# A change to a kernel

A Trainium2 kernel in raw Bass. Each change is traced through the code before it is run; then its result is given, and at the end why.

## The inputs

From the reference program:

~~~python
kernel_name = 'mk_prb_d1_jaxref_r4_b132f3'
~~~

The reference program's inputs, by name, type and shape:

~~~text
L0_attn_x: float32 [4, 2048, 256]
L0_attn_Wq: float32 [256, 1024]
L0_attn_bq: float32 [1024]
L0_attn_Wk: float32 [256, 1024]
L0_attn_bk: float32 [1024]
L0_attn_Wv: float32 [256, 1024]
L0_attn_bv: float32 [1024]
L0_attn_Wo: float32 [1024, 256]
L0_attn_bo: float32 [256]
L0_ffn_Wq: float32 [256, 256]
L0_ffn_routers: float32 [255, 256]
L0_ffn_leaf_keys: float32 [256, 256]
L0_ffn_leaf_values: float32 [256, 256]
L0_ffn_Wout_w: float32 [256, 256]
L0_ffn_Wout_b: float32 [256]
~~~

## The kernel

This version passes the check below.

~~~python
from contextlib import ExitStack
import concourse.bass as bass
from concourse import mybir
ALU = mybir.AluOpType
ACT = mybir.ActivationFunctionType
F32 = mybir.dt.float32
F32R = mybir.dt.float32r
P = 128
HEADS, D = 16, 64
PAIRS = HEADS // 2
TOK = 512
CH = TOK // P
CHUNKS = TOK // D
AUG = D + 1
HALF = PAIRS // 2
EPS_ATTN = 1e-6
EPS_NORM = 1e-5
W0, W1, S0, S1, O0, O1 = range(6)
def unit_fills(g, p, blocks):
    n = g * PAIRS + p
    ahead = divmod(n + 2, PAIRS) if n + 2 < blocks * PAIRS else None
    more = g + 1 < blocks
    fills = []
    if ahead:
        fills += [(("K", ahead[1], ahead[0]), W0), (("Q", ahead[1], ahead[0]), W1)]
    fills.append((("oT", p, g), O0))
    if p == 0:
        fills += [(("V1", 0, g), S0), (("V1", 1, g), S1)]
    if p == 1:
        fills += [(("V1", 2, g), S0)]
    if p == 2:
        fills += [(("V1", 3, g), S0)]
        if more:
            fills += [(("xT", 0, g + 1), S1), (("xT", 1, g + 1), O1)]
    if p in (3, 4):
        fills += [(("leaf", p - 3, g), S0)]
        if more:
            fills += [(("V0", p - 3, g + 1), S1)]
    if p in (5, 6) and more:
        fills += [(("V0", p - 3, g + 1), S0), (("gate", p - 5, g + 1), S1)]
    if p == 7:
        fills += [(("y", 0, g), S0), (("y", 1, g), S1)]
    if ahead:
        fills.append((("kT", ahead[1], ahead[0]), W0))
    return fills
FIRST = [(("xT", 0, 0), W0), (("xT", 1, 0), W1), (("V0", 0, 0), O1), (("V0", 1, 0), W0), (("tree", 0, 0), W1),
         (("V0", 2, 0), O1), (("K", 0, 0), W0), (("V0", 3, 0), O1), (("Q", 0, 0), W1), (("tree", 1, 0), O0),
         (("gate", 0, 0), S0), (("gate", 1, 0), S1), (("kT", 0, 0), W0), (("K", 1, 0), W0), (("Q", 1, 0), W1),
         (("kT", 1, 0), W0)]
def attention_and_tree_layer(nc, x, Wq, bq, Wk, bk, Wv, bv, Wo, bo,
                             tree_Wq, routers, leaf_keys, leaf_values, Wout_w, Wout_b, out):
    batches, seq, hid = x.shape
    KT_ = hid // P
    PER_BATCH = seq // TOK
    BLOCKS = batches * PER_BATCH
    UNITS = BLOCKS * PAIRS
    inner = HEADS * D
    leaves = leaf_values.shape[0]
    nodes = routers.shape[0]
    depth = leaves.bit_length() - 1
    LT = leaves // P
    LEVEL_STEPS = 2 * depth + 1
    assert KT_ == 2 and LT == 2 and nodes == leaves - 1 and Wq.shape[1] == inner
    x_rows = x.rearrange("b (t c p) d -> (b t) p c d", c=CH, p=P)
    out_rows = out.rearrange("b (t c p) d -> (b t) p c d", c=CH, p=P)
    bank_of, count_of, uses = {}, {}, [0] * 6
    uses_before = {}
    def enter(fills):
        for name, bank in fills:
            uses[bank] += 1
            bank_of[name], count_of[name] = bank, uses[bank]
    enter(FIRST)
    for n in range(UNITS):
        uses_before[n] = list(uses)
        enter(unit_fills(n // PAIRS, n % PAIRS, BLOCKS))
    def is_first(n):
        return (n // PAIRS) % PER_BATCH == 0
    def is_last(n):
        return (n // PAIRS) % PER_BATCH == PER_BATCH - 1
    sums_after, total = {}, 0
    for n in range(UNITS):
        total += CHUNKS - (1 if is_last(n) else 0)
        sums_after[n] = total
    sums_after[-1] = 0
    with ExitStack() as ctx:
        def sb(name, shape, dt=F32):
            return ctx.enter_context(nc.sbuf_tensor(name, shape, dt))
        def sem(name):
            return ctx.enter_context(nc.semaphore(name))
        wq = sb("wq", [P, 2, KT_, inner], F32R)
        wk = sb("wk", [P, 2, KT_, inner], F32R)
        wv = sb("wv", [P, 2, KT_, inner], F32R)
        wo = sb("wo", [P, 2, PAIRS, hid], F32R)
        route = sb("route", [P, 2, KT_, leaves], F32R)
        tree_w = sb("tree_w", [P, 2, LT, hid], F32R)
        ident = sb("ident", [P, P])
        bias_rows = sb("bias_rows", [2 * PAIRS, P])
        neg_bias = sb("neg_bias", [P, 2 * PAIRS])
        bias_one = sb("bias_one", [P, 2 * PAIRS])
        bv_all = sb("bv_all", [P, inner])
        y_bias = sb("y_bias", [P, 2, hid])
        minus_half = sb("minus_half", [P, CH])
        x_in = sb("x_in", [P, 2, CH, hid])
        y_buf = sb("y_buf", [P, CH, hid])
        xn = sb("xn", [P, CH, hid])
        stats = sb("stats", [P, CH, 6])
        mean_var = sb("mean_var", [P, CH, 2])
        rstd = sb("rstd", [P, CH])
        xnT = sb("xnT", [P, 2, 2, KT_, TOK], F32R)
        v_aug = sb("v_aug", [P, 2, CH, 2 * HALF * AUG])
        ffn_tok = sb("ffn_tok", [P, CH * leaves * 2 + CH * leaves // 2])
        gate = ffn_tok[:, 0:CH * leaves].rearrange("p (c n) -> p c n", c=CH)
        leaf_even = ffn_tok[:, CH * leaves:2 * CH * leaves].rearrange("p (c n) -> p c n", c=CH)
        leaf_odd = ffn_tok[:, 2 * CH * leaves:].rearrange("p (c n) -> p c n", c=CH)
        leafT = sb("leafT", [P, 2, LT, TOK], F32R)
        kT = sb("kT", [P, 2, TOK])
        qT = sb("qT", [P, 2, TOK])
        ex = sb("ex", [P, 2, TOK])
        k_tok = sb("k_tok", [P, CH, P])
        aT = sb("aT", [P, 2, 2, CH, D])
        snaps = sb("snaps", [P, CHUNKS - 1, AUG])
        state = sb("state", [P, 2, PAIRS, AUG])
        o_tok = sb("o_tok", [P, 2, CH // 2, P])
        den = sb("den", [P, 2, CH])
        rden = sb("rden", [P, 2, CH])
        with nc.sbuf_tensor("stage", [P, 4, KT_ * inner], F32) as stage:
            pass
        oT = sb("oT", [P, 2, PAIRS, TOK], F32R)
        def weight_halves(weights, staged, tiles, source):
            staged = staged.rearrange("p (t n) -> p t n", t=tiles)
            source = source.rearrange("(t p) n -> p t n", p=P)
            if tiles == KT_:
                at = [(slice(None), slice(None), slice(i * inner // 2, (i + 1) * inner // 2)) for i in range(2)]
            else:
                at = [(slice(None), slice(i * tiles // 2, (i + 1) * tiles // 2), slice(None)) for i in range(2)]
            return [(source[a], staged[a], weights[:, 0][a], weights[:, 1][a]) for a in at]
        halves = {}
        for j, (name, weights, tiles, source) in enumerate((("wv", wv, KT_, Wv), ("wk", wk, KT_, Wk),
                                                            ("wq", wq, KT_, Wq), ("wo", wo, PAIRS, Wo))):
            for i, parts in enumerate(weight_halves(weights, stage[:, j], tiles, source)):
                halves[f"{name}{i}"] = parts
        HI_ORDER = ["wv0", "wv1", "wk0", "wk1", "wq0", "wq1", "wo0", "wo1"]
        LO_VECTOR = ["wv0", "wk0", "wq0", "wo0", "wo1"]
        LO_POOL = ["wv1", "wk1", "wq1"]
        small = [ffn_tok[:, i * 2 * hid:(i + 1) * 2 * hid].rearrange("p (t n) -> p t n", t=2) for i in range(4)]
        routers_in, tree_wq_in, leaf_in, wout_in = small
        tree_cols = [xn[:, 0:2].rearrange("p c n -> p (c n)"), xn[:, 2:4].rearrange("p c n -> p (c n)"),
                     k_tok[:, :, :].rearrange("p c n -> p (c n)")]
        leafvT, woutT, routersT = [t.rearrange("p (t n) -> p t n", t=2) for t in tree_cols]
        def banks(name):
            return ctx.enter_context(nc.psum_tensor(name, [P, 2, 512], F32))
        w_pair, s_pair, o_pair, kv_pair = banks("w_pair"), banks("s_pair"), banks("o_pair"), banks("kv_pair")
        bank_at = [pair[:, i] for pair in (w_pair, s_pair, o_pair) for i in range(2)]
        def psum_of(name):
            return bank_at[bank_of[name]]
        loaded = {n: sem(f"{n}_loaded") for n in ("wv0", "wv1", "wk0", "wk1", "wq0", "wq1", "wo0", "wo1",
                                                  "small", "bias", "bv", "y_bias")}
        x_loaded = [sem("x0_loaded"), sem("x1_loaded")]
        x_consumed = sem("x_consumed")
        ident_ready = sem("ident_ready")
        consts_ready = sem("consts_ready")
        ones_ready = sem("ones_ready")
        split_hi = sem("split_hi")
        split_lo = sem("split_lo")
        split_lo_pool = sem("split_lo_pool")
        biasT_filled = sem("biasT_filled")
        bias_ready = sem("bias_ready")
        treeT_filled = sem("treeT_filled")
        treeT_ready = sem("treeT_ready")
        route_filled = sem("route_filled")
        route_hi = sem("route_hi")
        route_ready = sem("route_ready")
        pool_step = sem("pool_step")
        stats_step = sem("stats_step")
        moments_ready = sem("moments_ready")
        rstd_ready = sem("rstd_ready")
        xn_ready = sem("xn_ready")
        filled = [sem(f"bank{i}_filled") for i in range(6)]
        drained = [sem(f"bank{i}_drained") for i in range(6)]
        hi_ready = sem("hi_ready")
        relu_ready = sem("relu_ready")
        exp_ready = sem("exp_ready")
        s_filled = sem("s_filled")
        s_copied = sem("s_copied")
        a_masked = sem("a_masked")
        kv_filled = sem("kv_filled")
        sum_ready = sem("sum_ready")
        o_begun = sem("o_begun")
        o_filled = sem("o_filled")
        den_step = sem("den_step")
        o_normed = sem("o_normed")
        oT_hi = sem("oT_hi")
        leaf_step = sem("leaf_step")
        y_stored = sem("y_stored")
        def passes(lhs, rhs):
            return ((lhs(0), rhs(0)), (lhs(0), rhs(1)), (lhs(1), rhs(0)))
        def split_low(eng, name, done):
            _, staged, hi, lo = halves[name]
            eng.wait_ge(split_hi, HI_ORDER.index(name) + 1)
            eng.tensor_tensor(lo, staged, hi.bitcast(F32), ALU.subtract).then_inc(done, 1)
        hi_count, his = {}, 0
        for name in [("xT", 0, 0), ("xT", 1, 0), ("tree", 0, 0), ("tree", 1, 0)] + \
                [f for n in range(UNITS) for f, _ in unit_fills(n // PAIRS, n % PAIRS, BLOCKS) if f[0] in ("xT", "leaf")]:
            his += 1
            hi_count[name] = his
        exp_order = [f for f, _ in FIRST if f[0] in "KQ"] + \
            [f for n in range(UNITS) for f, _ in unit_fills(n // PAIRS, n % PAIRS, BLOCKS) if f[0] in "KQ"]
        exp_count = {f: i + 1 for i, f in enumerate(exp_order)}
        block = ctx.enter_context(nc.Block())
        @block.sync
        def _(sp):
            sp.dma_start(x_in[:, 0], x_rows[0]).then_inc(x_loaded[0], 16)
            for i, b in enumerate((bq, bk)):
                sp.dma_start(bias_rows[i * PAIRS:(i + 1) * PAIRS, :],
                             b.rearrange("(r n) -> r n", n=P)).then_inc(loaded["bias"], 16)
            sp.wait_ge(consts_ready, 1)
            sp.dma_start(routers_in[:, 0], routers[0:P, :]).then_inc(loaded["small"], 16)
            sp.dma_start(routers_in[0:nodes - P, 1], routers[P:nodes, :]).then_inc(loaded["small"], 16)
            for dst, src in ((tree_wq_in, tree_Wq), (leaf_in, leaf_values), (wout_in, Wout_w)):
                sp.dma_start(dst, src.rearrange("(t p) n -> p t n", p=P)).then_inc(loaded["small"], 16)
            def load(name):
                source, staged, _, _ = halves[name]
                sp.dma_start(staged, source).then_inc(loaded[name], 16)
            load("wv0")
            load("wv1")
            sp.dma_start(bv_all[:, :], bv.partition_broadcast(P)).then_inc(loaded["bv"], 16)
            for name in ("wk0", "wk1", "wq0", "wq1"):
                load(name)
            sp.dma_start(x_in[:, 1], x_rows[1]).then_inc(x_loaded[1], 16)
            sp.dma_start(y_bias[:, 0], bo.partition_broadcast(P)).then_inc(loaded["y_bias"], 16)
            sp.dma_start(y_bias[:, 1], Wout_b.partition_broadcast(P)).then_inc(loaded["y_bias"], 16)
            load("wo0")
            load("wo1")
            for g in range(BLOCKS):
                if g + 2 < BLOCKS:
                    sp.wait_ge(x_consumed, g + 1)
                    sp.dma_start(x_in[:, g % 2], x_rows[g + 2]).then_inc(x_loaded[g % 2], 16)
                for i in range(2):
                    name = ("y", i, g)
                    sp.wait_ge(drained[bank_of[name]], count_of[name])
                    sp.dma_start(out_rows[g, :, 2 * i:2 * i + 2, :],
                                 y_buf[:, 2 * i:2 * i + 2, :]).then_inc(y_stored, 16)
            sp.wait_ge(y_stored, 32 * BLOCKS)
        @block.gpsimd
        def _(pool):
            pool.memset(routers_in[:, 1], 0.0).then_inc(consts_ready, 1)
            pool.memset(ident[:, :], 0.0).then_inc(pool_step, 1)
            pool.wait_ge(pool_step, 1)
            pool.affine_select(out=ident[:, :], in_=ident[:, :], compare_op=ALU.not_equal, fill=1.0, base=0,
                               pattern=[[-1, P]], channel_multiplier=1).then_inc(ident_ready, 1)
            pool.memset(minus_half[:, :], -0.5).then_inc(pool_step, 1)
            def ones(half):
                heads = v_aug[:, half].rearrange("p c (h e) -> p c h e", e=AUG)
                pool.memset(heads[:, :, :, D:AUG].rearrange("p c h e -> p c (h e)"), 1.0)\
                    .then_inc(ones_ready, 1)
            def inverse_deviation(g):
                pool.wait_ge(moments_ready, g + 1)
                pool.tensor_scalar(rstd[:, :], mean_var[:, :, 1], EPS_NORM, None, ALU.add).then_inc(rstd_ready, 1)
                pool.wait_ge(rstd_ready, 2 * g + 1)
                pool.tensor_tensor(rstd[:, :], rstd[:, :], minus_half[:, :], ALU.pow).then_inc(rstd_ready, 1)
            pool.wait_ge(pool_step, 2)
            inverse_deviation(0)
            ones(0)
            ones(1)
            for name in LO_POOL:
                split_low(pool, name, split_lo_pool)
            pool.wait_ge(loaded["y_bias"], 32)
            pool.tensor_tensor(y_bias[:, 0], y_bias[:, 0], y_bias[:, 1], ALU.add).then_inc(pool_step, 1)
            pool.wait_ge(pool_step, 3)
            def mask(n):
                pool.wait_ge(s_copied, n + 1)
                for a in range(2):
                    part = aT[a * D:(a + 1) * D, n % 2].rearrange("p h c q -> p (h c) q")
                    pool.affine_select(out=part, in_=part, compare_op=ALU.is_ge, fill=0.0, base=0,
                                       pattern=[[0, 2 * CH], [1, D]], channel_multiplier=-1).then_inc(a_masked, 1)
                pool.wait_ge(a_masked, 2 * n + 2)
            def residual(g):
                if g:
                    pool.wait_ge(y_stored, 32 * g)
                pool.wait_ge(x_loaded[g % 2], 16 * (g // 2 + 1))
                pool.tensor_tensor(y_buf[:, :, :], x_in[:, g % 2],
                                   y_bias[:, 0].unsqueeze(1).to_broadcast([P, CH, hid]), ALU.add)\
                    .then_inc(x_consumed, 1)
            def gates(g):
                for i in range(2):
                    name = ("gate", i, g)
                    pool.wait_ge(drained[bank_of[name]], count_of[name])
                pool.tensor_scalar(gate, gate, 0.5, 0.5, ALU.mult, ALU.add).then_inc(leaf_step, 1)
            def level(l, g):
                n = 1 << l
                bufs = (leaf_even, leaf_odd)
                src, dst = bufs[l % 2], bufs[(l + 1) % 2]
                kids = dst[:, :, 0:2 * n].rearrange("p c (n k) -> p c n k", k=2)
                left, right = kids[:, :, :, 0], kids[:, :, :, 1]
                g_l = gate[:, :, n - 1:2 * n - 1]
                pool.wait_ge(leaf_step, g * LEVEL_STEPS + 2 * l + 1)
                if l == 0:
                    pool.tensor_copy(right, g_l).then_inc(leaf_step, 1)
                    pool.tensor_scalar(left, g_l, -1.0, 1.0, ALU.mult, ALU.add).then_inc(leaf_step, 1)
                    return
                pool.tensor_tensor(right, src[:, :, 0:n], g_l, ALU.mult).then_inc(leaf_step, 1)
                pool.wait_ge(leaf_step, g * LEVEL_STEPS + 2 * l + 2)
                pool.tensor_tensor(left, src[:, :, 0:n], right, ALU.subtract).then_inc(leaf_step, 1)
            FIRST_LEVELS = {0: range(0, 5), 1: range(5, 7), 2: range(7, depth)}
            mask(0)
            gates(0)
            pool.wait_ge(leaf_step, 1)
            for n in range(UNITS):
                g, p = divmod(n, PAIRS)
                if n + 1 < UNITS:
                    mask(n + 1)
                if p == 0:
                    if g + 1 < BLOCKS:
                        inverse_deviation(g + 1)
                    residual(g)
                    pool.wait_ge(x_consumed, g + 1)
                if n in FIRST_LEVELS:
                    for l in FIRST_LEVELS[n]:
                        level(l, 0)
                    pool.wait_ge(leaf_step, 2 * FIRST_LEVELS[n][-1] + 3)
                if p == PAIRS - 1 and g + 1 < BLOCKS:
                    gates(g + 1)
                    for l in range(depth):
                        level(l, g + 1)
                    pool.wait_ge(leaf_step, (g + 2) * LEVEL_STEPS)
        @block.scalar
        def _(act):
            def split_high(name):
                _, staged, hi, _ = halves[name]
                act.wait_ge(loaded[name], 16)
                act.activation(hi, staged, ACT.Copy).then_inc(split_hi, 1)
            def high(name, dst, n_cols=TOK):
                act.wait_ge(filled[bank_of[name]], count_of[name])
                act.activation(dst, psum_of(name)[:, 0:n_cols], ACT.Copy).then_inc(hi_ready, 1)
            def exponential(name):
                kind, p, _ = name
                slot = 0 if kind == "K" else 1
                col = p + (PAIRS if kind == "K" else 0)
                act.wait_ge(filled[bank_of[name]], count_of[name])
                act.activation(ex[:, slot], psum_of(name), ACT.Relu, scale=-1.0, bias=neg_bias[:, col:col + 1])\
                   .then_inc(relu_ready, 1)
                act.wait_ge(relu_ready, exp_count[name])
                act.activation(ex[:, slot], ex[:, slot], ACT.Exp, scale=-1.0).then_inc(exp_ready, 1)
            def half_gates(name):
                i = name[1]
                act.wait_ge(filled[bank_of[name]], count_of[name])
                act.activation(gate[:, 2 * i:2 * i + 2, :].rearrange("p c n -> p (c n)"), psum_of(name),
                               ACT.Tanh, scale=0.5).then_inc(drained[bank_of[name]], 1)
            def copy_keys(name):
                act.wait_ge(filled[bank_of[name]], count_of[name])
                act.activation(k_tok[:, :, :].rearrange("p c n -> p (c n)"), psum_of(name), ACT.Copy)\
                   .then_inc(drained[bank_of[name]], 1)
            def high_of_output(name):
                _, p, g = name
                if g == 0 and p == 0:
                    act.wait_ge(split_lo, len(LO_VECTOR))
                    act.wait_ge(split_lo_pool, len(LO_POOL))
                act.wait_ge(filled[bank_of[name]], count_of[name])
                act.activation(oT[:, 0, p], psum_of(name), ACT.Copy).then_inc(oT_hi, 1)
            def copy_scores(n):
                act.wait_ge(s_filled, n + 1)
                act.activation(aT[:, n % 2].rearrange("p h c q -> p h (c q)"), s_pair[:, :, 0:CH * D],
                               ACT.Copy).then_inc(s_copied, 1)
            def copy_tree(i, src, dst):
                act.wait_ge(treeT_filled, i + 1)
                act.activation(dst, src, ACT.Copy).then_inc(treeT_ready, 1)
            copy_tree(0, bank_at[S0], tree_cols[2])
            split_high("wv0")
            for t in range(KT_):
                high(("xT", t, 0), xnT[:, 0, 0, t])
            split_high("wv1")
            act.wait_ge(route_filled, 1)
            act.activation(route[:, 0].rearrange("p t n -> p (t n)"), kv_pair[:, 0], ACT.Copy).then_inc(route_hi, 1)
            copy_tree(1, bank_at[S1], tree_cols[0])
            copy_tree(2, bank_at[O0], tree_cols[1])
            split_high("wk0")
            split_high("wk1")
            high(("tree", 0, 0), tree_w[:, 0, 0], hid)
            split_high("wq0")
            split_high("wq1")
            act.wait_ge(bias_ready, 2)
            exponential(("K", 0, 0))
            exponential(("Q", 0, 0))
            high(("tree", 1, 0), tree_w[:, 0, 1], hid)
            for i in range(2):
                half_gates(("gate", i, 0))
            copy_keys(("kT", 0, 0))
            split_high("wo0")
            exponential(("K", 1, 0))
            copy_scores(0)
            split_high("wo1")
            exponential(("Q", 1, 0))
            copy_keys(("kT", 1, 0))
            for n in range(UNITS):
                if n + 1 < UNITS:
                    copy_scores(n + 1)
                for name, _ in unit_fills(n // PAIRS, n % PAIRS, BLOCKS):
                    kind, i, g = name
                    if kind in "KQ":
                        exponential(name)
                    elif kind == "oT":
                        high_of_output(name)
                    elif kind == "kT":
                        copy_keys(name)
                    elif kind == "xT":
                        high(name, xnT[:, g % 2, 0, i])
                    elif kind == "leaf":
                        high(name, leafT[:, 0, i])
                    elif kind == "gate":
                        half_gates(name)
        @block.vector
        def _(dve):
            def layer_norm(g):
                dve.wait_ge(x_loaded[g % 2], 16 * (g // 2 + 1))
                for c in range(CH):
                    dve.bn_stats(stats[:, c], x_in[:, g % 2, c]).then_inc(stats_step, 1)
                for c in range(CH):
                    dve.wait_ge(stats_step, g * CH + c + 1)
                    last = dve.bn_aggr(mean_var[:, c], stats[:, c])
                last.then_inc(moments_ready, 1)
            def normalise(g):
                dve.wait_ge(moments_ready, g + 1)
                dve.wait_ge(rstd_ready, 2 * g + 2)
                if g == 1:
                    dve.wait_ge(filled[bank_of["tree", 1, 0]], count_of["tree", 1, 0])
                for c in range(CH):
                    last = dve.tensor_scalar(xn[:, c], x_in[:, g % 2, c], mean_var[:, c, 0:1], rstd[:, c:c + 1],
                                             ALU.subtract, ALU.mult)
                last.then_inc(xn_ready, 1)
            def low(name, dst, hi, n_cols=TOK):
                dve.wait_ge(hi_ready, hi_count[name])
                dve.tensor_tensor(dst, psum_of(name)[:, 0:n_cols], hi.bitcast(F32), ALU.subtract)\
                   .then_inc(drained[bank_of[name]], 1)
            def phi(name):
                kind, p, _ = name
                slot, dst = (0, kT) if kind == "K" else (1, qT)
                col = p + (PAIRS if kind == "K" else 0)
                dve.wait_ge(exp_ready, exp_count[name])
                dve.scalar_tensor_tensor(out=dst[:, p % 2], in0=psum_of(name), scalar=bias_one[:, col:col + 1],
                                         in1=ex[:, slot], op0=ALU.add, op1=ALU.max)\
                   .then_inc(drained[bank_of[name]], 1)
            def values(name):
                half, c, _ = int(name[0][1]), name[1], name[2]
                n = 2 * HALF * D
                dst = v_aug[:, half, c].rearrange("p (h e) -> p h e", e=AUG)[:, :, 0:D]
                dve.wait_ge(filled[bank_of[name]], count_of[name])
                dve.tensor_tensor(dst, psum_of(name).rearrange("p (h e) -> p h e", e=D),
                                  bv_all[:, half * n:(half + 1) * n].rearrange("p (h e) -> p h e", e=D), ALU.add)\
                   .then_inc(drained[bank_of[name]], 1)
            def low_of_output(name):
                _, p, g = name
                dve.wait_ge(oT_hi, g * PAIRS + p + 1)
                dve.tensor_tensor(oT[:, 1, p], psum_of(name), oT[:, 0, p].bitcast(F32), ALU.subtract)\
                   .then_inc(drained[bank_of[name]], 1)
            def output(name):
                i = name[1]
                dve.wait_ge(x_consumed, name[2] + 1)
                dve.wait_ge(filled[bank_of[name]], count_of[name])
                dve.tensor_tensor(y_buf[:, 2 * i:2 * i + 2], psum_of(name).rearrange("p (c d) -> p c d", d=hid),
                                  y_buf[:, 2 * i:2 * i + 2], ALU.add)\
                   .then_inc(drained[bank_of[name]], 1)
            def norm(n):
                v = o_pair[:, :, 0:CH * AUG].rearrange("p b (t e) -> p b t e", e=AUG)
                dve.wait_ge(o_filled, n + 1)
                dve.tensor_scalar(den[:, :, :], v[:, :, :, D], EPS_ATTN, None, ALU.add).then_inc(den_step, 1)
                dve.wait_ge(den_step, 2 * n + 1)
                dve.reciprocal(rden[:, :, :], den[:, :, :]).then_inc(den_step, 1)
                dve.wait_ge(den_step, 2 * n + 2)
                dve.tensor_tensor(o_tok[:, :, :, :].rearrange("p b t (h e) -> p b (t h) e", e=D), v[:, :, :, 0:D],
                                  rden[:, :, :].unsqueeze(3).to_broadcast([P, 2, CH, D]), ALU.mult)\
                   .then_inc(o_normed, 1)
            def carry(n):
                g, p = divmod(n, PAIRS)
                done = sums_after[n - 1]
                dve.wait_ge(kv_filled, n + 1)
                for c in range(CHUNKS):
                    added = kv_pair[:, c % 2, (c // 2) * AUG:(c // 2 + 1) * AUG]
                    if c == CHUNKS - 1 and is_last(n):
                        return
                    dst = state[:, g % 2, p] if c == CHUNKS - 1 else snaps[:, c]
                    if c == 0 and is_first(n):
                        dve.tensor_copy(dst, added).then_inc(sum_ready, 1)
                        continue
                    if c:
                        dve.wait_ge(sum_ready, done + c)
                    so_far = state[:, (g - 1) % 2, p] if c == 0 else snaps[:, c - 1]
                    dve.tensor_tensor(dst, added, so_far, ALU.add).then_inc(sum_ready, 1)
            layer_norm(0)
            normalise(0)
            split_low(dve, "wv0", split_lo)
            dve.wait_ge(biasT_filled, 1)
            dve.tensor_scalar(neg_bias[:, :], kv_pair[:, 1, 0:2 * PAIRS], -1.0, None, ALU.mult).then_inc(bias_ready, 1)
            dve.tensor_scalar(bias_one[:, :], kv_pair[:, 1, 0:2 * PAIRS], 1.0, None, ALU.add).then_inc(bias_ready, 1)
            for t in range(KT_):
                low(("xT", t, 0), xnT[:, 0, 1, t], xnT[:, 0, 0, t])
            dve.wait_ge(route_hi, 1)
            dve.tensor_tensor(route[:, 1].rearrange("p t n -> p (t n)"), kv_pair[:, 0],
                              route[:, 0].bitcast(F32).rearrange("p t n -> p (t n)"), ALU.subtract)\
               .then_inc(route_ready, 1)
            dve.wait_ge(loaded["bv"], 16)
            values(("V0", 0, 0))
            values(("V0", 1, 0))
            split_low(dve, "wk0", split_lo)
            low(("tree", 0, 0), tree_w[:, 1, 0], tree_w[:, 0, 0], hid)
            values(("V0", 2, 0))
            split_low(dve, "wq0", split_lo)
            phi(("K", 0, 0))
            values(("V0", 3, 0))
            phi(("Q", 0, 0))
            low(("tree", 1, 0), tree_w[:, 1, 1], tree_w[:, 0, 1], hid)
            layer_norm(1)
            split_low(dve, "wo0", split_lo)
            phi(("K", 1, 0))
            split_low(dve, "wo1", split_lo)
            carry(0)
            phi(("Q", 1, 0))
            for n in range(UNITS):
                g, p = divmod(n, PAIRS)
                if n + 1 < UNITS:
                    carry(n + 1)
                norm(n)
                if p == PAIRS - 1 and g + 2 < BLOCKS:
                    layer_norm(g + 2)
                for name, _ in unit_fills(g, p, BLOCKS):
                    kind, i, b = name
                    if kind in "KQ":
                        phi(name)
                    elif kind == "oT":
                        low_of_output(name)
                    elif kind in ("V0", "V1"):
                        values(name)
                    elif kind == "xT":
                        low(name, xnT[:, b % 2, 1, i], xnT[:, b % 2, 0, i])
                    elif kind == "leaf":
                        low(name, leafT[:, 1, i], leafT[:, 0, i])
                    elif kind == "y":
                        output(name)
                if p == 0 and g + 1 < BLOCKS:
                    normalise(g + 1)
        @block.tensor
        def _(pe):
            def split_product(dst, lhs, rhs, tiles):
                steps = [s for t in range(tiles) for s in passes(lambda a, t=t: lhs(a, t), lambda a, t=t: rhs(a, t))]
                for i, (l, r) in enumerate(steps):
                    last = pe.matmul(dst, l, r, start=i == 0, stop=i == len(steps) - 1)
                return last
            Y_TILES = list(range(PAIRS, PAIRS + LT)) + list(range(PAIRS))
            def output_rows(dst, i, g):
                for c in (2 * i, 2 * i + 1):
                    cols = slice(c * P, (c + 1) * P)
                    for t in Y_TILES:
                        if c == 0 and t == PAIRS - 1:
                            pe.wait_ge(drained[bank_of["oT", t, g]], count_of["oT", t, g])
                        for j, (a, b) in enumerate(((0, 0), (0, 1), (1, 0))):
                            last = pe.matmul(dst[:, (c % 2) * hid:(c % 2 + 1) * hid],
                                             oT[:, a, t, cols] if t < PAIRS else leafT[:, a, t - PAIRS, cols],
                                             wo[:, b, t] if t < PAIRS else tree_w[:, b, t - PAIRS],
                                             start=t == Y_TILES[0] and j == 0, stop=t == Y_TILES[-1] and j == 2)
                return last
            def fill(name):
                kind, i, g = name
                bank, dst = bank_of[name], psum_of(name)
                if count_of[name] > 1:
                    pe.wait_ge(drained[bank], count_of[name] - 1)
                if kind in "KQ":
                    wt = wk if kind == "K" else wq
                    last = split_product(dst, lambda a, t: wt[:, a, t, i * P:(i + 1) * P],
                                         lambda a, t: xnT[:, g % 2, a, t], KT_)
                elif kind in ("V0", "V1"):
                    half, n = int(kind[1]), 2 * HALF * D
                    last = split_product(dst, lambda a, t: xnT[:, g % 2, a, t, i * P:(i + 1) * P],
                                         lambda a, t: wv[:, a, t, half * n:(half + 1) * n], KT_)
                elif kind in ("xT", "leaf"):
                    src = xn if kind == "xT" else leaf_even
                    for c in range(CH):
                        last = pe.transpose(dst[:, c * P:(c + 1) * P], src[:, c, i * P:(i + 1) * P], ident[:, :])
                elif kind == "gate":
                    for j in range(2):
                        c = 2 * i + j
                        last = split_product(dst[:, j * leaves:(j + 1) * leaves],
                                             lambda a, t: xnT[:, g % 2, a, t, c * P:(c + 1) * P],
                                             lambda a, t: route[:, a, t], KT_)
                elif kind == "tree":
                    for t in range(KT_):
                        last = pe.matmul(dst[:, 0:hid], leafvT[:, t, i * P:(i + 1) * P], woutT[:, t],
                                         start=t == 0, stop=t == KT_ - 1)
                elif kind == "kT":
                    for c in range(CH):
                        last = pe.transpose(dst[:, c * P:(c + 1) * P], kT[:, i % 2, c * P:(c + 1) * P], ident[:, :])
                elif kind == "oT":
                    for c in range(CH):
                        to = dst[:, c * P:(c + 1) * P].rearrange("p (a q) -> p a q", a=2)
                        last = pe.transpose(to[:, ::-1] if c % 2 else to, o_tok[:, c % 2, c // 2], ident[:, :])
                else:
                    last = output_rows(dst, i, g)
                last.then_inc(filled[bank], 1)
            def until_drained(name):
                pe.wait_ge(drained[bank_of[name]], count_of[name])
            def rows_of(i):
                return slice(i * D, (i + 1) * D)
            def scores(n):
                p = n % PAIRS
                for t in range(CH):
                    for h in range(2):
                        for a in range(2):
                            at = slice(t * P + a * D, t * P + (a + 1) * D)
                            last = pe.matmul(s_pair[rows_of(a), h, t * D:(t + 1) * D], kT[rows_of(h), p % 2, at],
                                             qT[rows_of(h), p % 2, at], start=True, stop=True)
                last.then_inc(s_filled, 1)
            def outer_products(n):
                p = n % PAIRS
                half = p // HALF
                for t in range(CH):
                    for a in range(2):
                        for h in range(2):
                            off = (2 * (p % HALF) + h) * AUG
                            last = pe.matmul(kv_pair[rows_of(h), a, t * AUG:(t + 1) * AUG],
                                             k_tok[rows_of(a), t, rows_of(h)],
                                             v_aug[rows_of(a), half, t, off:off + AUG], start=True, stop=True)
                last.then_inc(kv_filled, 1)
            def output_at(t, h, a):
                at = (t // 2 * 2 + h) * AUG
                return o_pair[rows_of(a ^ t % 2), t % 2, at:at + AUG]
            def from_state(n, turn):
                g, p = divmod(n, PAIRS)
                begun = set()
                for t in range(CH):
                    h = t % 2 ^ turn
                    for a in range(2):
                        c = 2 * t + a
                        if c == 0 and is_first(n):
                            continue
                        before = state[rows_of(h), (g - 1) % 2, p] if c == 0 else snaps[rows_of(h), c - 1]
                        half = (t % 2, a ^ t % 2)
                        last = pe.matmul(output_at(t, h, a), qT[rows_of(h), p % 2, t * P + a * D:t * P + (a + 1) * D],
                                         before, start=turn == 0 and half not in begun, stop=False,
                                         skip_group_check=True)
                        begun.add(half)
                last.then_inc(o_begun, 1)
            def from_chunk(n):
                p = n % PAIRS
                half = p // HALF
                for t2 in range(CH // 2):
                    for h in range(2):
                        off = (2 * (p % HALF) + h) * AUG
                        for t in (2 * t2, 2 * t2 + 1):
                            for a in range(2):
                                last = pe.matmul(output_at(t, h, a), aT[rows_of(a), n % 2, h, t],
                                                 v_aug[rows_of(a), half, t, off:off + AUG], start=False, stop=True,
                                                 skip_group_check=True)
                last.then_inc(o_filled, 1)
            def outer_products_when_ready(n):
                g, p = divmod(n, PAIRS)
                if p in (0, HALF):
                    for c in range(CH):
                        until_drained((f"V{p // HALF}", c, g))
                until_drained(("kT", p, g))
                outer_products(n)
            def scores_when_ready(n):
                g, p = divmod(n, PAIRS)
                until_drained(("Q", p, g))
                if n:
                    for bank in (S0, S1):
                        pe.wait_ge(drained[bank], uses_before[n - 1][bank])
                    pe.wait_ge(s_copied, n)
                else:
                    for i in range(2):
                        until_drained(("gate", i, 0))
                scores(n)
            def tiled(n):
                more = n + 1 < UNITS
                if n >= 0:
                    for bank in (O0, O1):
                        pe.wait_ge(drained[bank], uses_before[n][bank])
                    if n:
                        pe.wait_ge(o_normed, n)
                    pe.wait_ge(sum_ready, sums_after[n])
                    from_state(n, 0)
                if more:
                    scores_when_ready(n + 1)
                if n >= 0:
                    pe.wait_ge(o_begun, 2 * n + 1)
                    from_state(n, 1)
                if more:
                    outer_products_when_ready(n + 1)
                if n >= 0:
                    pe.wait_ge(o_begun, 2 * n + 2)
                    pe.wait_ge(a_masked, 2 * n + 2)
                    from_chunk(n)
            pe.wait_ge(ident_ready, 1)
            pe.wait_ge(loaded["bias"], 32)
            pe.transpose(kv_pair[:, 1, 0:2 * PAIRS], bias_rows[:, :], ident[0:2 * PAIRS, 0:2 * PAIRS])\
              .then_inc(biasT_filled, 1)
            pe.wait_ge(loaded["small"], 80)
            for src, dst in ((routers_in, bank_at[S0]), (leaf_in, bank_at[S1]), (wout_in, bank_at[O0])):
                v = dst.rearrange("p (t n) -> p t n", t=2)
                for i in range(2):
                    for j in range(2):
                        last = pe.transpose(v[:, i, j * P:(j + 1) * P], src[:, j, i * P:(i + 1) * P], ident[:, :])
                last.then_inc(treeT_filled, 1)
            pe.wait_ge(xn_ready, 1)
            fill(("xT", 0, 0))
            fill(("xT", 1, 0))
            pe.wait_ge(treeT_ready, 1)
            for i in range(KT_):
                for t in range(KT_):
                    last = pe.matmul(kv_pair[:, 0, i * leaves:(i + 1) * leaves], tree_wq_in[:, t, i * P:(i + 1) * P],
                                     routersT[:, t], start=t == 0, stop=t == KT_ - 1)
            last.then_inc(route_filled, 1)
            pe.wait_ge(split_lo, LO_VECTOR.index("wv0") + 1)
            until_drained(("xT", 0, 0))
            until_drained(("xT", 1, 0))
            fill(("V0", 0, 0))
            fill(("V0", 1, 0))
            pe.wait_ge(treeT_ready, 3)
            fill(("tree", 0, 0))
            fill(("V0", 2, 0))
            pe.wait_ge(split_lo, LO_VECTOR.index("wk0") + 1)
            fill(("K", 0, 0))
            fill(("V0", 3, 0))
            pe.wait_ge(split_lo, LO_VECTOR.index("wq0") + 1)
            fill(("Q", 0, 0))
            fill(("tree", 1, 0))
            pe.wait_ge(route_ready, 1)
            fill(("gate", 0, 0))
            fill(("gate", 1, 0))
            until_drained(("K", 0, 0))
            fill(("kT", 0, 0))
            fill(("K", 1, 0))
            pe.wait_ge(ones_ready, 2)
            pe.wait_ge(bias_ready, 2)
            tiled(-1)
            fill(("Q", 1, 0))
            until_drained(("K", 1, 0))
            fill(("kT", 1, 0))
            pe.wait_ge(split_lo_pool, len(LO_POOL))
            pe.wait_ge(split_lo, len(LO_VECTOR))
            for n in range(UNITS):
                tiled(n)
                for name, bank in unit_fills(n // PAIRS, n % PAIRS, BLOCKS):
                    kind, i, g = name
                    if bank in (S0, S1) and n + 1 < UNITS:
                        pe.wait_ge(s_copied, n + 2)
                    if bank in (O0, O1):
                        pe.wait_ge(o_normed, n + 1)
                    if kind == "xT":
                        pe.wait_ge(xn_ready, g + 1)
                    if kind == "V0" and i == 0:
                        for t in range(KT_):
                            until_drained(("xT", t, g))
                    if kind == "leaf" and i == 0:
                        pe.wait_ge(leaf_step, (g + 1) * LEVEL_STEPS)
                    if kind == "y" and i == 0:
                        for t in range(LT):
                            until_drained(("leaf", t, g))
                    if kind == "kT":
                        until_drained(("K", i, g))
                    fill(name)
_INS = ['L0_attn_x', 'L0_attn_Wq', 'L0_attn_bq', 'L0_attn_Wk', 'L0_attn_bk', 'L0_attn_Wv', 'L0_attn_bv',
        'L0_attn_Wo', 'L0_attn_bo', 'L0_ffn_Wq', 'L0_ffn_routers', 'L0_ffn_leaf_keys', 'L0_ffn_leaf_values',
        'L0_ffn_Wout_w', 'L0_ffn_Wout_b']
def kernel(**inputs):
    import numpy as _np
    import concourse.bacc as _bacc
    from concourse import mybir as _mybir
    from concourse.bass_utils import run_bass_kernel_spmd as _run
    nc = _bacc.Bacc("TRN2", target_bir_lowering=False, num_devices=1)
    arrays, args = {}, []
    for name in _INS:
        a = _np.ascontiguousarray(inputs[name])
        arrays[f"in_{name}_dram"] = a
        args.append(nc.dram_tensor(f"in_{name}_dram", a.shape, _mybir.dt.from_np(a.dtype), kind="ExternalInput").ap())
    shape = inputs['L0_attn_x'].shape
    out = nc.dram_tensor("out_dram", shape, _mybir.dt.float32, kind="ExternalOutput").ap()
    attention_and_tree_layer(nc, *args, out)
    r = _run(nc, [arrays], core_ids=[0])
    return r.results[0]["out_dram"]
~~~

## The check

Each version is built for the chip and then run in the instruction-level simulator with its race detector on. The run must end, and the outputs must be finite and agree with the reference within bounds. A version can fail by a data race, a semaphore race, a deadlock, NaN or inf, wrong values, a read of memory that it has not written, or a refusal by the build. The simulator fills memory that was never written with NaN and refuses most reads of bytes that still belong to an earlier tile.

## Change 1, to the kernel above

~~~diff
--- before.py
+++ after.py
@@ -20,28 +20,30 @@
     n = g * PAIRS + p
     ahead = divmod(n + 2, PAIRS) if n + 2 < blocks * PAIRS else None
     more = g + 1 < blocks
+    own = [(("oT", p, g), S0)]
     fills = []
     if ahead:
-        fills += [(("K", ahead[1], ahead[0]), W0), (("Q", ahead[1], ahead[0]), W1)]
-    fills.append((("oT", p, g), O0))
+        fills.append((("K", ahead[1], ahead[0]), W0))
     if p == 0:
-        fills += [(("V1", 0, g), S0), (("V1", 1, g), S1)]
+        fills += [(("V1", 0, g), O1), (("V1", 1, g), S1)]
     if p == 1:
-        fills += [(("V1", 2, g), S0)]
+        fills += [(("V1", 2, g), S1)]
     if p == 2:
-        fills += [(("V1", 3, g), S0)]
         if more:
-            fills += [(("xT", 0, g + 1), S1), (("xT", 1, g + 1), O1)]
+            fills += [(("xT", 0, g + 1), O0), (("xT", 1, g + 1), O1)]
+        fills += [(("V1", 3, g), S1)]
     if p in (3, 4):
-        fills += [(("leaf", p - 3, g), S0)]
+        fills += [(("leaf", p - 3, g), O1)]
         if more:
             fills += [(("V0", p - 3, g + 1), S1)]
     if p in (5, 6) and more:
-        fills += [(("V0", p - 3, g + 1), S0), (("gate", p - 5, g + 1), S1)]
-    if p == 7:
-        fills += [(("y", 0, g), S0), (("y", 1, g), S1)]
+        fills += [(("V0", p - 3, g + 1), O1), (("gate", p - 5, g + 1), S1)]
+    if p == PAIRS - 1:
+        fills += own + [(("y", 0, g), O1), (("y", 1, g), S1)]
     if ahead:
-        fills.append((("kT", ahead[1], ahead[0]), W0))
+        fills += [(("kT", ahead[1], ahead[0]), W0), (("Q", ahead[1], ahead[0]), W1)]
+    if p < PAIRS - 1:
+        fills += own
     return fills
 FIRST = [(("xT", 0, 0), W0), (("xT", 1, 0), W1), (("V0", 0, 0), O1), (("V0", 1, 0), W0), (("tree", 0, 0), W1),
          (("V0", 2, 0), O1), (("K", 0, 0), W0), (("V0", 3, 0), O1), (("Q", 0, 0), W1), (("tree", 1, 0), O0),
@@ -473,6 +475,8 @@
                 g, p = divmod(n, PAIRS)
                 done = sums_after[n - 1]
                 dve.wait_ge(kv_filled, n + 1)
+                if n:
+                    dve.wait_ge(o_begun, 2 * n)
                 for c in range(CHUNKS):
                     added = kv_pair[:, c % 2, (c // 2) * AUG:(c // 2 + 1) * AUG]
                     if c == CHUNKS - 1 and is_last(n):
@@ -677,12 +681,12 @@
                     pe.wait_ge(sum_ready, sums_after[n])
                     from_state(n, 0)
                 if more:
-                    scores_when_ready(n + 1)
+                    outer_products_when_ready(n + 1)
                 if n >= 0:
                     pe.wait_ge(o_begun, 2 * n + 1)
                     from_state(n, 1)
                 if more:
-                    outer_products_when_ready(n + 1)
+                    scores_when_ready(n + 1)
                 if n >= 0:
                     pe.wait_ge(o_begun, 2 * n + 2)
                     pe.wait_ge(a_masked, 2 * n + 2)
@@ -741,7 +745,7 @@
                     kind, i, g = name
                     if bank in (S0, S1) and n + 1 < UNITS:
                         pe.wait_ge(s_copied, n + 2)
-                    if bank in (O0, O1):
+                    if bank in (O0, O1) or kind == "oT":
                         pe.wait_ge(o_normed, n + 1)
                     if kind == "xT":
                         pe.wait_ge(xn_ready, g + 1)
~~~

### Trace

1. The diff, hunk by hunk.
 - `unit_fills`: `oT` moves from O0 to S0 and to the end of the unit, except at p=7, where it precedes `y`. `Q` moves behind `kT`. `V1`, `V0`, `leaf`, `xT` and `y` are redistributed over O0, O1 and S1.
 - `carry`: `if n: dve.wait_ge(o_begun, 2 * n)` is added.
 - `tiled`: `outer_products_when_ready(n + 1)` and `scores_when_ready(n + 1)` trade places around `from_state(n, 1)`.
 - Fill loop: `kind == "oT"` joins the `o_normed` wait.

2. Lists by hand.
 - p=0: K W0, V1.0 O1, V1.1 S1, kT W0, Q W1, oT S0.
 - p=2: K, xT0 O0, xT1 O1, V1.3 S1, kT, Q, oT.
 - p=3: K, leaf0 O1, V0.0 S1, kT, Q, oT.
 - p=5: K, V0.2 O1, gate0 S1, kT, Q, oT.
 - p=7: K, oT S0, y0 O1, y1 S1, kT, Q.
 - The last unit has only oT, y0, y1.
 - All three engines walk the same list. `bank_of`, `count_of`, `uses_before`, `hi_count` and `exp_count` are built from it too, so no hand-written count goes stale.

3. Does each bank's drain chain stay sound? `fill` waits `drained[bank] >= count_of[name] - 1`. S0 takes gate 0 once (drained by ACT) and then only oT (drained by DVE). S1 mixes DVE and ACT drains (`gate`). Increment k+1 needs a fill that waited for k, so mixed engines cannot satisfy a wait out of order. The Pool's wait for `gate` and SP's wait for y0 on O1 name counts in this same chain.

4. oT in S0 against the scores.
 - At unit n=0, `tiled(0)` puts scores(1) in S0 and S1. Then oT(0) waits `s_copied >= 2`, so ACT has finished reading both banks.
 - In the other direction, scores(2) in `tiled(1)` waits `drained[S0] >= uses_before[1][S0]`. That is gate 0 plus oT(0), or 2, so DVE's low read is over.
 - At the last unit the `s_copied` wait is skipped. Unit UNITS-2 already waited for `s_copied >= UNITS`, and no later scores exist.
 - ACT's high read and DVE's low read of S0 are ordered by `oT_hi`. No two engines meet in that bank.

5. What does oT read? `o_tok` comes from `norm(n)`, which increments `o_normed`. With S0 no longer in `(O0, O1)`, the old condition would miss it; `or kind == "oT"` restores `n + 1`. norm(n+1) overwrites `o_tok` after `o_filled >= n+2`, an increment on a matmul behind the oT transposes. The Trainium skill's tensor-engine page says matmuls start and complete in program order, which closes that reuse.

6. The swap in `tiled`: snaps. `from_state(n, 1)` reads `snaps`, and carry(n+1) rewrites them. Formerly `kv_filled` came after that read; now outer_products(n+1) precede it. Can DVE overwrite early? carry(n+1) now also waits `o_begun >= 2n+2`, which is the increment of `from_state(n, 1)`. For n+1=1 that is 2, the second turn of unit 0. carry(0) has no earlier reader. The bound is exact.

7. kv_pair. outer_products(n+1) overwrites what carry(n) read. `tiled(n)` begins with `sum_ready >= sums_after[n]`, carry(n)'s last sum. For a last block the eighth chunk is never read. `tiled(-1)` writes kv_pair after `route_ready` (already waited for before the gates) and `bias_ready >= 2`, so the tree and bias readers have gone.

8. Does the new wait make a cycle?
 - DVE at iteration n stands in carry(n+1), before norm(n). It needs outer_products(n+1) and from_state(n,1).
 - Those need kT(n+1) drained by ACT, which is in unit n-1's list. They also need V drains: V1.3 from p=2 before p=4, V0.3 from p=6 before the next p=0, both in finished DVE iterations.
 - from_state(n,0) needs norm(n-1), carry(n) and the O drains of unit n-1, all earlier on DVE.
 - scores(n+1) then need Q(n+1) and the S drains of unit n-1, also earlier. There is no loop.

9. Prelude. `tiled(-1)` now wants kT(0) before Q(0) and the gates. ACT runs `copy_keys(("kT", 0, 0))` before K(1) and `copy_scores(0)`; DVE has done V0.3 and phi Q(0) before waiting in carry(0). carry(0) waits only `kv_filled`. It proceeds.

10. Unit 7. y0 waits `drained[S0] >= count` of oT 7 inside `output_rows`. oT 7 is filled first, and ACT and DVE serve K then oT before y. S0's count covers oT 0..6 as well. leafT is covered by `until_drained(("leaf", t, g))`, now on O1. DVE reaches `output` only after low_of_output, as PE expects.

11. Q after kT: which buffers move? phi Q(n+2) writes `qT[:, n%2]`. Its readers from_state(n,0), from_state(n,1) and scores(n) precede Q's fill on PE. `ex[:, 1]` is rewritten only after a W1 fill, which waited for the previous phi's drain. scores(n+1) waits on Q only, but kT(n+1)'s fill already waited for K(n+1). K, then kT, on W0 keep their order. k_tok is rewritten after kT(n+2)'s fill, behind outer_products(n+1).

12. O banks. Fills into O0 or O1 wait `o_normed >= n+1`, and from_state(n+1,0) waits for both banks' `uses_before[n+1]`. xT moved into O0 is read by ACT, then by DVE after `hi_ready`. leaf in O1 still waits on `leaf_step` and goes high to low.

 Bits: turn 0 starts each of the four (bank, row half) pairs. The skipped c=0 on a first unit is covered by t=2, which starts pair (0,0) and clears that pair's bits. By the Trainium skill's PSUM page, later matmuls without the flag then overwrite clear columns. Whatever a fill left behind does not matter.

13. Row tiles. The PSUM page warns that two row tiles must not write one bank together. from_state(n,1) still waits `o_begun >= 2n+1`, and from_chunk waits `2n+2`. The outer products target kv_pair with row tile a in bank a; scores keep row tile h in bank h. The swap brings no new sharing. In the fills, full-array transposes reach S0 only after `s_copied`.

14. oT also overlays `stage`. The first ACT write waits `split_lo` and `split_lo_pool` in full, keyed on g=0, p=0, which is still the first oT handled. In block g+1 the oT(0) high write needs a fill behind y's matmuls, so block g's reads are over. v_aug half 0 is rewritten from p=3's fills, after from_chunk(3); half 1 from p=0, after the previous block's last from_chunk.

15. Weighing. No fault was found on any schedule. The riskiest new access is carry(n+1) writing `snaps` while from_state(n,1) may still read them, closed by `dve.wait_ge(o_begun, 2 * n)`. Next is oT in S0, closed by `s_copied` and `uses_before`. The forecast is that the version passes.

Verdict before the run: it passes the check (chance of passing: 92 in 100).

### Result

The version passed the check.

## Why change 1 passed

A near version failed with a data race:

~~~text
RaceCondition: Single-core race (core 0)
WRITE(o_tok) without proper synchronization with prior op READ(o_tok) which is PE instruction #872, but this WRITE is only synchronized with PE instructions through #865.
Prior Instruction I-8950 :  PE Matmult wait:S[bank2_drained]>=8 out=[dt.float32@s_pair_set:[[1024, 128], [1, 128]]] in=[dt.float32@ident_set:[[128, 128], [1, 128]], dt.float32@o_tok_set:[[512, 128], [1, 128]]] start_tensor_calc=True stop_tensor_calc=True is_transpose=True tile_size=(128, 128) tile_position=(0, 0) 
[cut]
~~~

From that version to this one:

~~~diff
--- before.py
+++ after.py
@@ -746,5 +746,5 @@
                     if bank in (S0, S1) and n + 1 < UNITS:
                         pe.wait_ge(s_copied, n + 2)
-                    if bank in (O0, O1):
+                    if bank in (O0, O1) or kind == "oT":
                         pe.wait_ge(o_normed, n + 1)
                     if kind == "xT":
~~~

The easiest place to break is the read of `o_tok` by the `oT` transposes. `norm(n)` on VectorE writes `o_tok` after `o_filled`, and `o_normed` tells TensorE that it is done. The change moves `oT` to S0, so `if bank in (O0, O1):` alone no longer covers it; `or kind == "oT"` restores the wait for `n + 1`. In the kernel before the change, `oT` sat in O0, which the bank test covered.

The near version lacks only that clause. Its message has a TensorE transpose reading `o_tok` with `bank2_drained>=8`. Bank 2 is S0, with one gate and `oT` 0 to 6 before it, so this is `oT` 7 of block 0. The colliding write is likely `norm(7)`, ordered through #865 only, likely the end of `from_chunk(7)`. Six K matmuls then give 866 to 871, and the first transpose is #872.

Elsewhere in block 0 the order came by another path: kT's `until_drained(("K", i, g))` waits for a phi that VectorE issues after `norm(n)`, and `oT` follows kT. At p=7 `oT` comes before kT, with only K ahead of it.

The deciding rule is from the code and the message: a read and a write of the same bytes of one buffer on two engines need proper synchronization between them, here a semaphore wait.

On a chip. No chip run of this version is shown, and a pass in the simulator leaves that open.

The trace in hindsight. The forecast was right. Step 5 decided it: "the old condition would miss it" names what the near run shows, and the added clause closes it. Step 4's count of 2 for `uses_before[1][S0]` and step 6's bound of 2 for unit 1 both recount. Step 5 did not single out p=7, the unit where the missing wait shows, though step 2 lists `oT` there ahead of kT. The pass settles, in the simulator, the doubts on `snaps`, S0 and the swapped order; step 15 ranked `snaps` first, and no run of a version without the `carry` wait is shown.

To carry over. When a fill moves to another bank and a wait is chosen by bank, check that the wait for the fill's source buffer moves with it, above all in the unit where the fill comes earliest.
